# Rescheduling the layer-1 front pipeline around the edge-window, key-table and count preparation on the SP, PE, ACT and DVE queues

A Trainium2 kernel in raw Bass, reviewed for correctness before it was run.

## The reference

~~~python
import numpy as np
import jax
import jax.numpy as jnp
def _softmax(x, axis=-1):
    return jax.nn.softmax(x, axis=axis)
def _gelu(x):
    return jax.nn.gelu(x, approximate=True)
def _silu(x):
    return jax.nn.silu(x)
def _sigmoid(x):
    return jax.nn.sigmoid(x)
def _layernorm(x, axis=-1, eps=1e-05):
    m = jnp.mean(x, axis=axis, keepdims=True)
    v = jnp.var(x, axis=axis, keepdims=True)
    return (x - m) / jnp.sqrt(v + eps)
def _scatter_add(tgt, idx, src, axis=0):
    return tgt.at[idx].add(src)
def _segment_sum(src, seg, n):
    return jax.ops.segment_sum(src, seg, n)
kernel_name = 'mk_gnn_ffn_d1_gnn_r32_de2da1'
def setup_inputs(seed: int=0):
    np.random.seed(seed)
    _w = jnp.asarray
    def _rec_inputs():
        import jax
        import jax.numpy as jnp
        _gk = jax.random.key(seed)
        x = -0.0003713 + 1 * jax.random.normal(jax.random.fold_in(_gk, 1), (3125, 256), jnp.float32)
        _s = jax.random.randint(jax.random.fold_in(_gk, 2), (25000,), 0, 3125, jnp.int32)
        _d = jax.random.randint(jax.random.fold_in(_gk, 3), (25000,), 0, 3125, jnp.int32)
        _loop = jnp.arange(3125, dtype=jnp.int32)
        src = jnp.concatenate([_s, _d, _loop])
        dst = jnp.concatenate([_d, _s, _loop])
        _o = jnp.argsort(dst, stable=True)
        src = src[_o]
        dst = dst[_o]
        return (x, src, dst)
    x, src, dst = _rec_inputs()
    def _L0_gnn_setup():
        import jax, jax.numpy as jnp
        import numpy as np
        N_NODES = 50000
        N_EDGES = 25000
        D_IN = 256
        D_HID = 256
        D_OUT = 256
        EPS = 1e-12
        def _sage_conv(x, src, dst, W_proj, b_proj, W_l, b_l, W_r):
            n = x.shape[0]
            xp = jax.nn.relu(x @ W_proj + b_proj)
            msg_sum = jax.ops.segment_sum(xp[src], dst, num_segments=n)
            cnt = jax.ops.segment_sum(jnp.ones_like(dst, dtype=x.dtype), dst, num_segments=n)
            aggr = msg_sum / jnp.maximum(cnt, 1.0)[:, None]
            out = aggr @ W_l + b_l + x @ W_r
            norm = jnp.linalg.norm(out, axis=-1, keepdims=True)
            return out / jnp.maximum(norm, EPS)
        key = jax.random.key(seed)
        ks = jax.random.split(key, 12)
        s = 1.0 / np.sqrt(D_IN)
        sh = 1.0 / np.sqrt(D_HID)
        inp = {'node_emb': jax.random.normal(ks[0], (N_NODES, D_IN), dtype=jnp.float32), 'edge_index': jax.random.randint(ks[1], (2, N_EDGES), 0, N_NODES, dtype=jnp.int64), 'W_proj1': jax.random.uniform(ks[2], (D_IN, D_IN), jnp.float32, -s, s), 'b_proj1': jax.random.uniform(ks[3], (D_IN,), jnp.float32, -s, s), 'W_l1': jax.random.uniform(ks[4], (D_IN, D_HID), jnp.float32, -s, s), 'b_l1': jax.random.uniform(ks[5], (D_HID,), jnp.float32, -s, s), 'W_r1': jax.random.uniform(ks[6], (D_IN, D_HID), jnp.float32, -s, s), 'W_proj2': jax.random.uniform(ks[7], (D_HID, D_HID), jnp.float32, -sh, sh), 'b_proj2': jax.random.uniform(ks[8], (D_HID,), jnp.float32, -sh, sh), 'W_l2': jax.random.uniform(ks[9], (D_HID, D_OUT), jnp.float32, -sh, sh), 'b_l2': jax.random.uniform(ks[10], (D_OUT,), jnp.float32, -sh, sh), 'W_r2': jax.random.uniform(ks[11], (D_HID, D_OUT), jnp.float32, -sh, sh)}
        return inp
    _L0_gnn_all = _L0_gnn_setup()
    _L0_gnn_in = {k: v for k, v in _L0_gnn_all.items() if k in ('W_proj1', 'b_proj1', 'W_l1', 'b_l1', 'W_r1', 'W_proj2', 'b_proj2', 'W_l2', 'b_l2', 'W_r2')}
    del _L0_gnn_all
    def _L0_ffn_setup():
        import jax, jax.numpy as jnp
        import numpy as np
        DIM = 256
        H = 8
        D = 64
        G = 64
        INNER = H * D
        SCALE = D ** (-0.5)
        key = jax.random.key(seed)
        ks = jax.random.split(key, 12)
        B, N = (4, 512)
        x = jax.random.normal(ks[0], (B, N, DIM), dtype=jnp.float32)
        s = lambda fan_in: 1.0 / np.sqrt(fan_in)
        W_fx = jax.random.normal(ks[1], (DIM, INNER), dtype=jnp.float32) * s(DIM)
        b_fx = jnp.zeros((INNER,), dtype=jnp.float32)
        W_x = jax.random.normal(ks[2], (DIM, INNER), dtype=jnp.float32) * s(DIM)
        b_x = jnp.zeros((INNER,), dtype=jnp.float32)
        A = jax.random.normal(ks[3], (G, D), dtype=jnp.float32)
        Q, _ = jnp.linalg.qr(A.T)
        W_slice = Q[:, :G].astype(jnp.float32)
        b_slice = jnp.zeros((G,), dtype=jnp.float32)
        W_q = jax.random.normal(ks[4], (D, D), dtype=jnp.float32) * s(D)
        W_k = jax.random.normal(ks[5], (D, D), dtype=jnp.float32) * s(D)
        W_v = jax.random.normal(ks[6], (D, D), dtype=jnp.float32) * s(D)
        W_out = jax.random.normal(ks[7], (INNER, DIM), dtype=jnp.float32) * s(INNER)
        b_out = jnp.zeros((DIM,), dtype=jnp.float32)
        temperature = jnp.ones((1, H, 1, 1), dtype=jnp.float32) * 0.5
        return {'x': x, 'W_fx': W_fx, 'b_fx': b_fx, 'W_x': W_x, 'b_x': b_x, 'W_slice': W_slice, 'b_slice': b_slice, 'W_q': W_q, 'W_k': W_k, 'W_v': W_v, 'W_out': W_out, 'b_out': b_out, 'temperature': temperature}
    _L0_ffn_all = _L0_ffn_setup()
    _L0_ffn_in = {k: v for k, v in _L0_ffn_all.items() if k in ('W_fx', 'b_fx', 'W_x', 'b_x', 'W_slice', 'b_slice', 'W_q', 'W_k', 'W_v', 'W_out', 'b_out', 'temperature')}
    del _L0_ffn_all
    return {'x': x, 'src': src, 'dst': dst, 'L0_gnn_W_proj1': _L0_gnn_in['W_proj1'], 'L0_gnn_b_proj1': _L0_gnn_in['b_proj1'], 'L0_gnn_W_l1': _L0_gnn_in['W_l1'], 'L0_gnn_b_l1': _L0_gnn_in['b_l1'], 'L0_gnn_W_r1': _L0_gnn_in['W_r1'], 'L0_gnn_W_proj2': _L0_gnn_in['W_proj2'], 'L0_gnn_b_proj2': _L0_gnn_in['b_proj2'], 'L0_gnn_W_l2': _L0_gnn_in['W_l2'], 'L0_gnn_b_l2': _L0_gnn_in['b_l2'], 'L0_gnn_W_r2': _L0_gnn_in['W_r2'], 'L0_ffn_W_fx': _L0_ffn_in['W_fx'], 'L0_ffn_b_fx': _L0_ffn_in['b_fx'], 'L0_ffn_W_x': _L0_ffn_in['W_x'], 'L0_ffn_b_x': _L0_ffn_in['b_x'], 'L0_ffn_W_slice': _L0_ffn_in['W_slice'], 'L0_ffn_b_slice': _L0_ffn_in['b_slice'], 'L0_ffn_W_q': _L0_ffn_in['W_q'], 'L0_ffn_W_k': _L0_ffn_in['W_k'], 'L0_ffn_W_v': _L0_ffn_in['W_v'], 'L0_ffn_W_out': _L0_ffn_in['W_out'], 'L0_ffn_b_out': _L0_ffn_in['b_out'], 'L0_ffn_temperature': _L0_ffn_in['temperature']}
def reference(x, src, dst, L0_gnn_W_proj1, L0_gnn_b_proj1, L0_gnn_W_l1, L0_gnn_b_l1, L0_gnn_W_r1, L0_gnn_W_proj2, L0_gnn_b_proj2, L0_gnn_W_l2, L0_gnn_b_l2, L0_gnn_W_r2, L0_ffn_W_fx, L0_ffn_b_fx, L0_ffn_W_x, L0_ffn_b_x, L0_ffn_W_slice, L0_ffn_b_slice, L0_ffn_W_q, L0_ffn_W_k, L0_ffn_W_v, L0_ffn_W_out, L0_ffn_b_out, L0_ffn_temperature):
    import jax
    import jax.numpy as jnp
    def _L0_gnn_ref(node_emb, edge_index, W_proj1, b_proj1, W_l1, b_l1, W_r1, W_proj2, b_proj2, W_l2, b_l2, W_r2):
        import jax, jax.numpy as jnp
        import numpy as np
        N_NODES = 50000
        N_EDGES = 25000
        D_IN = 256
        D_HID = 256
        D_OUT = 256
        EPS = 1e-12
        def _sage_conv(x, src, dst, W_proj, b_proj, W_l, b_l, W_r):
            n = x.shape[0]
            xp = jax.nn.relu(x @ W_proj + b_proj)
            msg_sum = jax.ops.segment_sum(xp[src], dst, num_segments=n)
            cnt = jax.ops.segment_sum(jnp.ones_like(dst, dtype=x.dtype), dst, num_segments=n)
            aggr = msg_sum / jnp.maximum(cnt, 1.0)[:, None]
            out = aggr @ W_l + b_l + x @ W_r
            norm = jnp.linalg.norm(out, axis=-1, keepdims=True)
            return out / jnp.maximum(norm, EPS)
        src, dst = (edge_index[0], edge_index[1])
        h = _sage_conv(node_emb, src, dst, W_proj1, b_proj1, W_l1, b_l1, W_r1)
        h = jax.nn.relu(h)
        out = _sage_conv(h, src, dst, W_proj2, b_proj2, W_l2, b_l2, W_r2)
        return out
    def _L0_ffn_ref(x, W_fx, b_fx, W_x, b_x, W_slice, b_slice, W_q, W_k, W_v, W_out, b_out, temperature):
        import jax, jax.numpy as jnp
        import numpy as np
        DIM = 256
        H = 8
        D = 64
        G = 64
        INNER = H * D
        SCALE = D ** (-0.5)
        B, N, _ = x.shape
        fx_mid = (x @ W_fx + b_fx).reshape(B, N, H, D).transpose(0, 2, 1, 3)
        x_mid = (x @ W_x + b_x).reshape(B, N, H, D).transpose(0, 2, 1, 3)
        temp = jnp.clip(temperature, 0.1, 5.0)
        slice_weights = jax.nn.softmax((x_mid @ W_slice + b_slice) / temp, axis=-1)
        slice_norm = slice_weights.sum(axis=2)
        slice_token = jnp.einsum('bhnc,bhng->bhgc', fx_mid, slice_weights)
        slice_token = slice_token / (slice_norm[..., None] + 1e-05)
        q = slice_token @ W_q
        k = slice_token @ W_k
        v = slice_token @ W_v
        attn = jax.nn.softmax(jnp.einsum('bhgc,bhkc->bhgk', q, k) * SCALE, axis=-1)
        out_slice = jnp.einsum('bhgk,bhkc->bhgc', attn, v)
        out_x = jnp.einsum('bhgc,bhng->bhnc', out_slice, slice_weights)
        out_x = out_x.transpose(0, 2, 1, 3).reshape(B, N, INNER)
        return out_x @ W_out + b_out
    edge_index = jnp.stack([src, dst])
    x = x + _L0_gnn_ref(_layernorm(x, axis=-1), edge_index, L0_gnn_W_proj1, L0_gnn_b_proj1, L0_gnn_W_l1, L0_gnn_b_l1, L0_gnn_W_r1, L0_gnn_W_proj2, L0_gnn_b_proj2, L0_gnn_W_l2, L0_gnn_b_l2, L0_gnn_W_r2)
    x = x + _L0_ffn_ref(_layernorm(x, axis=-1)[None], L0_ffn_W_fx, L0_ffn_b_fx, L0_ffn_W_x, L0_ffn_b_x, L0_ffn_W_slice, L0_ffn_b_slice, L0_ffn_W_q, L0_ffn_W_k, L0_ffn_W_v, L0_ffn_W_out, L0_ffn_b_out, L0_ffn_temperature)[0]
    return x
_drawn_inputs = setup_inputs
def setup_inputs(seed=0):
    import zlib
    import numpy as np
    out = dict(_drawn_inputs(seed))
    spreads = {'L0_ffn_b_fx': (0.0, 0.1),
     'L0_ffn_b_x': (0.0, 0.8),
     'L0_ffn_b_slice': (0.0, 0.8),
     'L0_ffn_b_out': (0.0, 0.1),
     'L0_ffn_temperature': (0.5, 0.6)}
    factors = {'L0_gnn_W_proj1': 8.0,
     'L0_gnn_b_proj1': 30.955,
     'L0_gnn_W_l1': 5.762,
     'L0_gnn_b_l1': 59.761,
     'L0_gnn_W_proj2': 5.268,
     'L0_ffn_W_x': 8.0,
     'L0_ffn_W_slice': 8.0,
     'L0_ffn_W_q': 8.0,
     'L0_ffn_W_k': 8.0,
     'L0_gnn_W_r1': 7.456}
    for name, (base, spread) in spreads.items():
        noise = np.random.default_rng([zlib.crc32(name.encode()), seed]).standard_normal(out[name].shape)
        drawn = base * np.exp(spread * noise) if base else spread * noise
        out[name] = jnp.asarray(drawn.astype(out[name].dtype))
    for name, factor in factors.items():
        out[name] = (out[name] * factor).astype(out[name].dtype)
    return out
~~~

## The kernel before

This version passed the check below.

Parts that the change does not touch are left out, as marked.

~~~python
from contextlib import ExitStack
import concourse.bass as bass
from concourse import mybir
ALU = mybir.AluOpType
ACT = mybir.ActivationFunctionType
AX_X = mybir.AxisListType.X
F32 = mybir.dt.float32
F16 = mybir.dt.float16
I32 = mybir.dt.int32
U32 = mybir.dt.uint32
P = 128
C = 256
KC = C // P
class Chain:
    def __init__(self, eng, sem):
        self.eng, self.sem, self.n, self.done = eng, sem, 0, 0
    def link(self, ins):
        ins.then_inc(self.sem, 1)
        self.n += 1
        self.eng.wait_ge(self.sem, self.done + self.n)
    def loop(self, passes, per):
        self.done = passes * per
        self.start, self.per = self.n, per
    def end(self, passes):
        assert self.n == self.start + self.per, (self.n - self.start, self.per)
        self.n, self.done = self.start + passes * self.per, 0
def kernel_body(nc, x, src, dst, Wp1, bp1, Wl1, bl1, Wr1, Wp2, bp2, Wl2, bl2, Wr2,
                        W_fx, b_fx, W_xT, b_xT, W_slice, b_slice, W_q, W_k, W_v, W_out, b_out,
                        temperature, out):
    N = x.shape[0]
    E = src.shape[0]
    TN = 125
    T = N // TN
    D5 = 5
    Q = N // D5
    WIN = P
    COARSE = 512
    ROW = E // TN
    KEYS = T * D5
    CT = 4
    CN = CT * TN
    CH = T // CT
    H, G = temperature.shape[1], W_slice.shape[1]
    D = W_slice.shape[0]
    INNER = H * D
    EPS_LN, EPS_NORM, EPS_SLICE = 1e-5, 1e-12, 1e-5
    SCALE = D ** -0.5
    assert T * TN == N and Q * D5 == N and ROW * TN == E and CH * CT + 1 == T and TN == 5 * T
    assert C == 2 * P and H * G == 4 * P and D == 64 and G == 64
    SUB = 4
    GC = CN // D5 // SUB
    GROUPS = CH * GC + TN // D5 // SUB + 1
    assert GC * SUB * D5 == CN and (GROUPS - 1) * SUB + 1 == Q and GC == T
    OH_SLOT = [q % 3 for q in range(GC - 1)] + [1]
    OH_AGE = [4, 2, 4] + [3] * (GC - 4) + [2]
    BANK = [2 + q % 2 for q in range(GC)]
    BANK_AGE = [1, 3] + [2] * (GC - 2)
    LEAD = 10
    TURN_AT, PROJECT_AT, WL_AT = 14, 18, 23
    LAST_AT = [8, 12, 16, 21]
    EARLY = T - 6
    EARLY_GROUPS = {n: [g for g in range(LEAD) if g * (T + 2 - EARLY) // LEAD == n - EARLY] for n in range(EARLY, T + 2)}
    HG = H * G
    PAIRS = HG // P
    R = 4
    RG = 5
    ROUNDS = ROW // RG
    GT = 5
    assert ROUNDS * RG == ROW and E % N == 0 and T % GT == 0
    g_sum_dram = nc.dram_tensor("g_sum_scratch", (T, TN, 2 * C), F32, kind="Internal").ap()
    g_y_dram = nc.dram_tensor("g_y_scratch", (N, 2 * C), F16, kind="Internal").ap()
    wxs_dram = nc.dram_tensor("wxs_scratch", (P, KC, HG), F32, kind="Internal").ap()
    bxs_dram = nc.dram_tensor("bxs_scratch", (1, HG), F32, kind="Internal").ap()
    xr2_dram = nc.dram_tensor("xr2_scratch", (T, TN, C), F32, kind="Internal").ap()
    xr_dram = nc.dram_tensor("xr_scratch", (T, TN, C), F32, kind="Internal").ap()
    xp_dram = nc.dram_tensor("xp_scratch", (N, 2 * C), F16, kind="Internal").ap()
    x1_dram = nc.dram_tensor("x1_scratch", (T, TN, C), F32, kind="Internal").ap()
    cnt_dram = nc.dram_tensor("cnt_scratch", (N,), F32, kind="Internal").ap()
# ... lines 79 to 81 left out
    with ExitStack() as ctx:
        def sb(name, shape, dt=F32):
            return ctx.enter_context(nc.sbuf_tensor(name, shape, dt))
        def sem(name):
            return ctx.enter_context(nc.semaphore(name))
# ... lines 87 to 89 left out
        ps = ctx.enter_context(nc.psum_tensor("ps", [P, 8, 512], F32))
# ... lines 91 to 128 left out
        thr = r.take([TN, TN])
        base5 = r.take([TN, 5])
        own = r.take([TN, T])
        rowmax = r.take([TN, 1])
# ... lines 133 to 142 left out
        coarse = r.take([TN, COARSE], I32)
        coarse_f = r.take([TN, COARSE])
        below5 = r.take([TN, 5])
        start5 = r.take([TN, 5])
        start5_i = r.take([TN, 5, 8], I32)
# ... lines 148 to 157 left out
        junk25 = r.take([TN, T, WIN], F16)
        junk5 = r.take([TN, 5, COARSE], F16)
        cnt = r.take([TN, T])
        cnt_row = r.take([TN, 1])
# ... lines 162 to 301 left out
        LAST = T - 1
        @block.sync
        def _(sp):
# ... lines 305 to 310 left out
                for w, d in ((wp, Wp), (wr, Wr), (wl, Wl)):
                    sp.dma_start(w[:, :, :], d.rearrange("(k p) c -> p k c", p=P)).then_inc(done, 16)
                sp.dma_start(bias_p[:, :], bp.rearrange("(k p) -> p k", p=P), allow_slow_non_contiguous=True).then_inc(done, 16)
                sp.dma_start(bias_l[:, :], bl.rearrange("(a c) -> a c", a=1).to_broadcast([P, C])).then_inc(done, 16)
            sp.dma_start(rows, dst.rearrange("(p k) -> p k", k=ROW)).then_inc(rows_in, 16)
            load_x(0, 0)
            load_x(1, 1)
            load_layer(Wp1, Wr1, Wl1, bp1, bl1, weights_in)
            sp.dma_start(temp, temperature.rearrange("a h b c -> a (h b c)")).then_inc(fold_in, 16)
            sp.dma_start(wxT, W_xT).then_inc(fold_in, 16)
            sp.dma_start(wsl, W_slice).then_inc(fold_in, 16)
            sp.dma_start(bxT, b_xT).then_inc(fold_in, 16)
            sp.dma_start(bsl, b_slice.rearrange("(a g) -> a g", a=1)).then_inc(fold_in, 16)
            sp.wait_ge(xn_ready, 1)
            load_x(2, 0)
            sp.wait_ge(xn_ready, 2)
            load_x(3, 1)
            sp.wait_ge(xn_ready, 3)
            load_x(4, 0)
            store_xr(0, 0)
            def load_and_store(i, par):
                t, m = 2 * i + 6 - par, 2 * i + 2 - par
                sp.wait_ge(xn_ready, 2 * i + 5 - par)
                load_x(t, par)
                store_xr(m, par)
            with sp.Fori(0, 2) as i:
                load_and_store(i, 1)
                load_and_store(i, 0)
            sp.wait_ge(fold_ready, 2)
            sp.dma_start(wxs_dram, wxs_o).then_inc(fold_stored, 16)
            sp.dma_start(bxs_dram, bxs_o.rearrange("a h g -> a (h g)")).then_inc(fold_stored, 16)
            with sp.Fori(2, 5) as i:
                load_and_store(i, 1)
                load_and_store(i, 0)
            sp.wait_ge(cnt_rows_ready, 1)
            sp.dma_start(cnt_dram.rearrange("(p c) -> p c", c=T), cnt).then_inc(cnt_out, 16)
            with sp.Fori(5, (T - 5) // 2) as i:
                load_and_store(i, 1)
                load_and_store(i, 0)
            for m in range(T - 4, T):
                store_xr(m, m % 2)
            sp.wait_ge(cnt_out, 16)
            sp.dma_start(rcnt[0:TN, :], cnt_dram.rearrange("(t p) -> p t", p=TN), allow_slow_non_contiguous=True).then_inc(cnt_in, 16)
            def load_xr(k, n, j, first, chunk=0):
                if not first:
                    if k == 0:
                        sp.wait_ge(x_turned[1], n - CT + 1)
                    else:
                        sp.wait_ge(x1_stored[j], 16 * chunk)
                sp.dma_start(o_t[:, j, :], (xr_dram, xr2_dram)[k][bass.ds(n, 1)].rearrange("a p c -> p (a c)")).then_inc(xr_loaded[k][j], 16)
            sp.wait_ge(x_turned[0], T)
            sp.wait_ge(xn_ready, T)
            sp.wait_ge(xr_stored[0][0], 16 * (T // 2 + 1))
            sp.wait_ge(xr_stored[0][1], 16 * (T // 2))
            for j in range(CT):
                load_xr(0, j, j, True)
            sp.wait_ge(y_done[0], T)
            sp.wait_ge(xr_done[0], T)
            sp.wait_ge(xr_ready[0], T)
            sp.wait_ge(xpT_ready[0], T)
            load_layer(Wp2, Wr2, Wl2, bp2, bl2, w2_in)
            with sp.Fori(1, CH) as ch:
                for j in range(CT):
                    load_xr(0, CT * ch + j, j, False)
            load_xr(0, LAST, 0, False)
            sp.wait_ge(agg_done[0], T)
            y_all = xp_dram.rearrange("(t p) c -> p t c", p=TN)
            for piece in range(3):
# ... lines 379 to 432 left out
        def _(pool):
# ... lines 434 to 436 left out
            pool.iota(thr, [[T, TN]], base=0, channel_multiplier=0, **small).then_inc(consts, 1)
            pool.iota(base5, [[D5, 5]], base=0, channel_multiplier=T, **small)
            pool.iota(own, [[1, T]], base=0, channel_multiplier=T, **small).then_inc(consts, 1)
            pool.affine_select(out=ident[:, :], in_=ones, compare_op=ALU.is_equal, fill=0.0, base=0,
# ... lines 441 to 446 left out
            pool.wait_ge(r0_ready, 1)
            pool.indirect_dma_start(picked, None, dst.rearrange("(p k) -> p k", k=ROW),
                                    bass.IndirectOffsetOnAxis(ap=r0_i.bitcast(U32), axis=0)).then_inc(row_in, 16)
            dst_1, src_1 = dst.rearrange("(e a) -> e a", a=1), src.rearrange("(e a) -> e a", a=1)
            pool.wait_ge(start_ready, 1)
            pool.indirect_dma_start(coarse, None, dst_1,
                                    bass.IndirectOffsetOnAxis(ap=start_i.bitcast(U32), axis=0)).then_inc(coarse_in, 16)
            pool.wait_ge(fine_ready, 1)
            for i in range(5):
                at = bass.IndirectOffsetOnAxis(ap=start5_i[:, i, 0:1].bitcast(U32), axis=0)
                pool.indirect_dma_start(win_d[:, i, :], None, dst_1, at).then_inc(win_in[i], 16)
                pool.indirect_dma_start(win_s[:, i, :], None, src_1, at).then_inc(win_in[i], 16)
            def general_tables(k):
                pool.dma_start(g_src[:, 0:ROW], src.rearrange("(p k) -> p k", k=ROW)).then_inc(g_tables_in, 16)
# ... lines 461 to 485 left out
            def general_gathers(k):
                table = g_y_dram if k == 0 else xp_dram
                def sweep(s_):
                    chunk = (T // GT) * k + s_
                    def group(i, slot):
# ... lines 491 to 493 left out
                        pool.tensor_copy(g_idx[:, (slot + 1) % RG, 0:1], g_src[:, bass.ds(RG * i + slot + 1, 1)]
                                         ).then_inc(g_idx_ready, 1)
                        pool.indirect_dma_start(g_rows[:, slot, :], None, table,
                                                bass.IndirectOffsetOnAxis(ap=g_idx[:, slot, 0:1].bitcast(U32), axis=0)
                                                ).then_inc(g_in[slot], 16)
# ... lines 499 to 583 left out
        def _(pe):
# ... lines 585 to 615 left out
                if not isinstance(n, int) or n >= 2:
                    times_wl(0, n - 2, par)
                if not isinstance(n, int) or 1 <= n <= T:
                    project(0, n - 1, 1 - par)
            def count(g, q):
                q %= GC
                bank, slot = BANK[q], OH_SLOT[q]
                pe.wait_ge(oh_ready, g + 1)
                if not isinstance(g, int) or g >= BANK_AGE[q]:
                    pe.wait_ge(stored, g - BANK_AGE[q] + 1)
                for a in range(SUB):
                    last = pe.matmul(ps[:, bank, a * KEYS:(a + 1) * KEYS], oh_low[:, slot * 2 + a // 2, :, a % 2],
                                     oh_key[:, slot * 2 + a // 2, :, a % 2], start=True, stop=True)
                last.then_inc(built, 1)
            pe.wait_ge(consts, 3)
            pe.wait_ge(step_ready, 1)
            pe.matmul(ps[0:TN, 3, 0:1], step, ones[0:TN, 0:1], start=True, stop=True).then_inc(r0_done, 1)
            front(0, 0)
            pe.wait_ge(weights_in, 16 * 5)
            for n in range(1, 5):
                front(n, n % 2)
            pe.wait_ge(fold_in, 16 * 5)
            for kc in range(KC):
                for h in range(H):
                    last = pe.matmul(ps[:, kc, h * G:(h + 1) * G], wxT[:, h, kc * P:(kc + 1) * P], wsl, start=True, stop=True)
            for h in range(H):
                last = pe.matmul(ps[0:1, 2, h * G:(h + 1) * G], bxT[:, h:h + 1], wsl, start=True, stop=True)
            last.then_inc(fold_done, 1)
            pe.wait_ge(rt_row, 1)
            pe.wait_ge(r0_ready, 1)
            pe.matmul(ps[:, 3, :], ones[0:1, :], rtemp_row.rearrange("a h g -> a (h g)"), start=True, stop=True).then_inc(rt_done, 1)
            for n in range(5, 11):
                front(n, n % 2)
            pe.wait_ge(fold_ready, 2)
            pe.wait_ge(keys_ready, 1)
            for i in range(5):
                if i >= 3:
                    pe.wait_ge(tables_ready, 2 * (i - 2))
                pe.transpose(ps[:, i % 3, 0:TN], key_f[:, i, :], ident[0:TN, 0:TN])
                pe.transpose(ps[:, i % 3, P:P + TN], low_f[:, i, :], ident[0:TN, 0:TN]).then_inc(turned, 1)
            front(11, 1)
            front(12, 0)
            with pe.Fori(0, (EARLY - 13) // 2) as i:
                front(2 * i + 13, 1)
                front(2 * i + 14, 0)
            pe.wait_ge(rt_ready, 1)
            pe.wait_ge(cnt_rows_ready, 1)
            pe.matmul(ps[0:1, 3, 0:1], cnt_row, ones[0:TN, 0:1], start=True, stop=True).then_inc(total_done, 1)
            pe.wait_ge(covered_ready, 1)
            pe.wait_ge(tables_ready, 10)
            for n in range(EARLY, T + 2):
                front(n, n % 2)
                for g in EARLY_GROUPS[n]:
                    count(g, g)
            pe.wait_ge(lo_ready[0], T)
            pe.wait_ge(xr_ready[0], T)
            is_covered = pe.value_load(covered[0:1, 0:1], min_val=0, max_val=1)
            def sum_tile(k, ch, j, general, steps):
                n = CT * ch + j
                if not isinstance(n, int) or n >= 2:
                    pe.wait_ge(sq_done[k], n - 1)
                if k == 0 and not general:
                    pe.wait_ge(stored, GC * ch + -(-T * (j + 1) // SUB) if not isinstance(n, int) or n < LAST else GROUPS)
                if general:
                    pe.wait_ge(g_sum_in[j], 16 * (ch + 1 + k * (CH + (j == 0))))
                    pe.matmul(ps[0:TN, j % 2, :], ident[0:TN, 0:TN], g_ring[0:TN, j, :], start=True, stop=True).then_inc(agg_done[k], 1)
                for t in range(T):
                    if not general:
                        if k == 1 and isinstance(n, int) and n == 0:
                            if t == LAST:
                                pe.wait_ge(lo_ready[1], T)
                            elif t % 8 == 0:
                                pe.wait_ge(y_in2[t // 8], 16)
                        last = pe.matmul(ps[0:TN, j % 2, :], adj[0:TN, t, bass.ds(TN * n, TN)], y[0:TN, t, :],
                                         start=(t == 0), stop=(t == LAST))
                        if t == LAST:
# ... lines 692 to 729 left out
            def layer_2(general):
                def chunk(ch, tiles=CT):
                    for j in range(tiles):
                        sum_tile(1, ch, j, general, lambda t: None)
                pe.wait_ge(sq_done[0], T)
                chunk(0)
# ... lines 736 to 884 left out
        def _(act):
# ... lines 886 to 898 left out
                    last = act.activation(xpT[:, par, mc, :], ps[:, 5, mc * TN:(mc + 1) * TN], ACT.Relu, bias=bias_p[:, mc:mc + 1])
                last.then_inc(xpT_ready[k], 1)
            def high(k, n, to):
                act.wait_ge(y_done[k], n + 1)
                act.activation(to, ps[0:TN, 6, 0:C], ACT.Copy).then_inc(hi_ready[k], 1)
            def table(i, at, to):
                act.wait_ge(turned, i + 1)
                act.activation(to[:, 0:Q].rearrange("e (p i) -> e i p", i=5)[:, i, :], ps[:, i % 3, at:at + TN],
                               ACT.Copy).then_inc(tables_ready, 1)
            def front(n, par):
                if not isinstance(n, int) or n < T:
                    turned_x(0, n, par)
                if not isinstance(n, int) or n >= 2:
                    high(0, n - 2, y[0:TN, bass.ds(n - 2, 1), 0:C].rearrange("p a c -> p (a c)"))
                if not isinstance(n, int) or 1 <= n <= T:
                    projected(0, n - 1, 1 - par)
                if not isinstance(n, int) or n + 2 < T:
                    std_of(n + 2, par)
            def store_counts(g, q):
                act.wait_ge(built, g + 1)
                if isinstance(g, int) and g == GROUPS - 1:
                    act.activation(adj[:, :, N - D5:N], ps[:, BANK[q % GC], 0:KEYS].rearrange("p (s d) -> p s d", s=T),
                                   ACT.Copy).then_inc(stored, 1)
                    return
                act.activation(adj[:, :, bass.ds(g * SUB * D5, SUB * D5)].rearrange("p s (q d) -> p q s d", q=SUB),
                               ps[:, BANK[q % GC], 0:SUB * KEYS].rearrange("p (q s d) -> p q s d", q=SUB, s=T),
                               ACT.Copy).then_inc(stored, 1)
            act.wait_ge(consts, 4)
            act.wait_ge(weights_in, 16 * 5)
            std_of(0, 0)
            std_of(1, 1)
            for n in range(11):
                front(n, n % 2)
            for i in range(5):
                table(i, 0, key_t)
                table(i, P, low_t)
            front(11, 1)
            front(12, 0)
            with act.Fori(0, (EARLY - 13) // 2) as i:
                front(2 * i + 13, 1)
                front(2 * i + 14, 0)
            act.wait_ge(cnt_out, 16)
            act.wait_ge(fold_stored, 32)
            act.wait_ge(total_done, 1)
            act.wait_ge(rt_ready, 1)
            for n in range(EARLY, T + 2):
                front(n, n % 2)
                for g in EARLY_GROUPS[n]:
                    store_counts(g, g)
            def squares(k, n, j):
                act.wait_ge(o_ready[k], n + 1)
                act.activation(ps[0:TN, j % 2, 0:C], o_t[:, j, :], ACT.Square, accum_out=ss[:, j:j + 1]).then_inc(sq_done[k], 1)
            def norms(k, ch, tiles):
                act.wait_ge(sq_done[k], CT * ch + tiles)
                act.activation(nrm[:, 0:tiles], ss[:, 0:tiles], ACT.Sqrt).then_inc(nrm_ready[k], 1)
            def half_high(n, par, stores):
                if not isinstance(n, int) or n >= 2:
                    act.wait_ge(y_half_stored[par], 16 * stores)
                high(1, n, y_half[:, par, 0:C])
            def chunk(ch, groups, nexts):
                for j in range(CT):
                    for t in range(T):
                        s = T * j + t
                        if s % SUB == 0 and s // SUB < groups:
                            store_counts(GC * ch + LEAD + s // SUB, LEAD + s // SUB)
                        if t == 7 and j > 0:
                            squares(0, CT * ch + j - 1, j - 1)
                        if t == 7 and j == 0 and nexts:
                            squares(0, CT * ch - 1, CT - 1)
                            norms(0, ch - 1, CT)
                        if nexts and t == TURN_AT:
                            turned_x(1, CT * (ch - 1) + j, j % 2)
# ... lines 971 to 1051 left out
        def _(dve):
# ... lines 1053 to 1075 left out
            def add_bias(k, n, par, stores):
                dve.wait_ge(xr_done[k], n + 1)
                if later(n, 2):
                    dve.wait_ge(xr_stored[k][par], 16 * stores)
                dve.tensor_tensor(xr_o[:, par, :], ps[0:TN, 7, 0:C], bias_l[0:TN, :], ALU.add).then_inc(xr_ready[k], 1)
            def front(n, par, loads):
                if not isinstance(n, int) or n + 1 < T:
# ... lines 1083 to 1100 left out
                dve.tensor_tensor(oh_low[:, pairs], iota_low.unsqueeze(1).to_broadcast(to[0]), one[0], ALU.is_equal)
                dve.tensor_tensor(oh_key[:, pairs], iota_key.unsqueeze(1).to_broadcast(to[1]), one[1], ALU.is_equal).then_inc(oh_ready, 1)
            dve.wait_ge(consts, 2)
            dve.wait_ge(rows_in, 16)
            c.link(dve.tensor_copy(rowmax, rows[:, ROW - 1:ROW]))
            dve.tensor_scalar(step, thr, rowmax, None, ALU.is_gt).then_inc(step_ready, 1)
            row_stats_x(0, 0, 1)
            row_moments(0, 0)
            dve.wait_ge(r0_done, 1)
            c.link(dve.tensor_scalar(r0, ps[0:TN, 3, 0:1], float(TN - 1), None, ALU.min))
            dve.tensor_copy(r0_i, r0).then_inc(r0_ready, 1)
            norm_x(0, 0)
            row_stats_x(1, 1, 1)
            row_moments(1, 1)
            dve.wait_ge(weights_in, 16 * 5)
            front(0, 0, 2)
            front(1, 1, 2)
            dve.wait_ge(row_in, 16)
            c.link(dve.tensor_copy(picked_f, picked))
            c.link(dve.tensor_scalar(junk[:, 0:ROW], picked_f, own[:, 0:1], None, ALU.is_lt, ALU.add, accum_out=below))
            c.link(dve.scalar_tensor_tensor(out=start, in0=r0, scalar=float(ROW), in1=below, op0=ALU.mult, op1=ALU.add))
            c.link(dve.tensor_scalar(start_c, start, float(E - COARSE), None, ALU.min))
            dve.tensor_copy(start_i, start_c).then_inc(start_ready, 1)
            front(2, 0, 3)
            front(3, 1, 3)
            dve.wait_ge(fold_in, 16 * 5)
            c.link(dve.tensor_scalar(rtemp, temp, 0.1, 5.0, ALU.max, ALU.min))
            c.link(dve.reciprocal(rtemp, rtemp))
            dve.tensor_copy(rtemp_row, rtemp.unsqueeze(2).to_broadcast([1, H, G])).then_inc(rt_row, 1)
            dve.wait_ge(coarse_in, 16)
            c.link(dve.tensor_copy(coarse_f, coarse))
            for i in range(5):
                last = dve.tensor_scalar(junk5[:, i], coarse_f, base5[:, i:i + 1], None, ALU.is_lt, ALU.add,
                                         accum_out=below5[:, i:i + 1])
            c.link(last)
            c.link(dve.tensor_scalar(start5, below5, start_c, float(E - WIN), ALU.add, ALU.min))
            dve.tensor_copy(start5_i[:, :, 0], start5).then_inc(fine_ready, 1)
            front(4, 0, 4)
            front(5, 1, 4)
            dve.wait_ge(fold_done, 1)
            dve.wait_ge(rt_done, 1)
            dve.tensor_copy(rtemp_all, ps[:, 3, :]).then_inc(rt_ready, 1)
            dve.wait_ge(rt_ready, 1)
            for kc in range(KC):
                last = dve.tensor_tensor(wxs_o[:, kc, :], ps[:, kc, :], rtemp_all, ALU.mult)
            last.then_inc(fold_ready, 1)
            c.link(dve.tensor_tensor(bxs_t, ps[0:1, 2, :].rearrange("p (h g) -> p h g", h=H),
                                     bsl.unsqueeze(1).to_broadcast([1, H, G]), ALU.add))
            dve.tensor_tensor(bxs_o, bxs_t, rtemp_row, ALU.mult).then_inc(fold_ready, 1)
            with dve.Fori(0, 2) as i:
                c.loop(i, 4)
                front(2 * i + 6, 0, i + 5)
                front(2 * i + 7, 1, i + 5)
            c.end(2)
            for i in range(5):
                dve.wait_ge(win_in[i], 32)
            dve.tensor_scalar(hi_i, win_s, 1.0 / TN, -0.496, ALU.mult, ALU.add)
            c.link(dve.tensor_copy(win_f, win_d))
            dve.scalar_tensor_tensor(out=low_f, in0=hi_i, scalar=-float(TN), in1=win_s, op0=ALU.mult, op1=ALU.add)
            c.link(dve.tensor_tensor(dl, win_f, base5.unsqueeze(2).to_broadcast([TN, 5, WIN]), ALU.subtract))
            dve.tensor_scalar(ge0, dl, 0.0, None, ALU.is_ge)
            c.link(dve.scalar_tensor_tensor(out=pair_f, in0=hi_i, scalar=float(D5), in1=dl, op0=ALU.mult, op1=ALU.add))
            c.link(dve.scalar_tensor_tensor(out=valid, in0=dl, scalar=float(D5), in1=ge0, op0=ALU.is_lt, op1=ALU.mult))
            dve.scalar_tensor_tensor(out=key_f, in0=pair_f, scalar=1.0, in1=valid, op0=ALU.add, op1=ALU.mult).then_inc(keys_ready, 1)
            front(10, 0, 7)
            front(11, 1, 7)
            for i in range(5):
                for d in range(D5):
                    col = D5 * i + d
                    last = dve.tensor_scalar(junk25[:, col, :], win_f[:, i], own[:, col:col + 1], None, ALU.is_equal, ALU.add,
                                             accum_out=cnt[:, col:col + 1])
            c.link(last)
            dve.tensor_reduce(cnt_row, cnt, AX_X, ALU.add).then_inc(cnt_rows_ready, 1)
            front(12, 0, 8)
            with dve.Fori(0, (EARLY - 13) // 2) as i:
                c.loop(i, 4)
                front(2 * i + 13, 1, i + 8)
                front(2 * i + 14, 0, i + 9)
            c.end((EARLY - 13) // 2)
            dve.wait_ge(total_done, 1)
            dve.tensor_scalar(covered[0:1, 0:1], ps[0:1, 3, 0:1], float(E), None, ALU.is_equal).then_inc(covered_ready, 1)
            dve.wait_ge(consts, 4)
            dve.wait_ge(tables_ready, 10)
            for n in range(EARLY, T + 2):
                front(n, n % 2, (n + 2) // 2 + 1)
                for g in EARLY_GROUPS[n]:
                    one_hots(g, g)
            dve.wait_ge(cnt_in, 16)
            c.link(dve.tensor_scalar(rcnt[0:TN, :], rcnt[0:TN, :], 1.0, None, ALU.max))
            dve.reciprocal(rcnt[0:TN, :], rcnt[0:TN, :]).then_inc(rcnt_ready, 1)
            dve.wait_ge(rcnt_ready, 1)
            is_covered = dve.value_load(covered[0:1, 0:1], min_val=0, max_val=1)
            def general_one_hots(k):
                def sweep(s_):
                    chunk, rel = (T // GT) * k + s_, (T // GT + 1) * k + s_
                    def group(i, slot):
                        kk = RG * i + slot
                        dve.wait_ge(g_rel_ready, rel + 1)
                        dve.wait_ge(g_free, ROW * chunk + kk + 1)
                        dve.tensor_scalar(g_oh[:, slot, :], g_iota, g_rel[:, bass.ds(kk, 1)], None, ALU.is_equal).then_inc(g_oh_ready, 1)
                    with dve.Fori(0, ROUNDS) as i:
                        for slot in range(RG):
                            group(i, slot)
                    dve.wait_ge(g_oh_ready, ROW * chunk + ROW)
                    dve.tensor_scalar(g_rel, g_rel, -float(GT * TN), None, ALU.add).then_inc(g_rel_ready, 1)
                    dve.wait_ge(g_swept, chunk + 1)
                    if not isinstance(chunk, int) or chunk > 0:
                        dve.wait_ge(g_sum_out, 16 * chunk)
                    dve.tensor_copy(g_sum, ps[0:TN, 0:GT, :]).then_inc(g_sum_ready, 1)
                if k:
                    dve.wait_ge(g_rel_ready, T // GT + 1)
                    dve.wait_ge(stored, GROUPS)
                    dve.wait_ge(g_tables_in, 64)
                    dve.tensor_copy(g_dst, g_dst_i).then_inc(g_dst_ready, 1)
                    dve.wait_ge(g_dst_ready, 1)
                    dve.wait_ge(g_iota_ready, 2)
                dve.tensor_copy(g_rel, g_dst).then_inc(g_rel_ready, 1)
                sweep(0)
                with dve.Fori(1, T // GT) as s_:
# ... lines 1220 to 1222 left out
            with dve.Else():
# ... lines 1224 to 1228 left out
                with dve.Fori(0, E // N) as s_:
                    g.loop(s_, T + 1)
                    dve.wait_ge(g_all_in, 16 * s_ + 16)
                    dve.tensor_copy(g_all, g_all_i).then_inc(g_all_used, 1)
                    dve.wait_ge(g_all_used, s_ + 1)
                    for t in range(T):
                        g.link(dve.tensor_scalar(g_eq, g_all, g_node[:, t:t + 1], None, ALU.is_equal, ALU.add,
                                                 accum_out=g_part[:, t:t + 1]))
                    g.link(dve.tensor_tensor(g_cnt, g_cnt, g_part, ALU.add))
                g.end(E // N)
                g.link(dve.tensor_scalar(g_cnt, g_cnt, 1.0, None, ALU.max))
                g.link(dve.reciprocal(rcnt[0:TN, :], g_cnt))
                dve.wait_ge(g_iota_ready, 1)
                general_one_hots(0)
            dve.nop()
            def combine(k, ch, j, n):
                dve.wait_ge(agg_done[k], n + 1)
                dve.wait_ge(xr_loaded[k][j], 16 * (ch + 1))
                for half in range(KC):
                    last = dve.scalar_tensor_tensor(out=o_t[:, j, :], in0=ps[0:TN, j % 2, half * C:(half + 1) * C],
                                                    scalar=rcnt[0:TN, bass.ds(n, 1)], in1=o_t[:, j, :],
                                                    op0=ALU.mult, op1=ALU.add)
                    if half == 0:
                        c.link(last)
                last.then_inc(o_ready[k], 1)
            def finish(k, ch, tiles):
                dve.wait_ge(nrm_ready[k], ch + 1)
                c.link(dve.tensor_scalar(nrm[:, 0:tiles], nrm[:, 0:tiles], EPS_NORM, None, ALU.max))
                c.link(dve.reciprocal(inv[:, 0:tiles], nrm[:, 0:tiles]))
                for j in range(tiles):
                    if k == 0:
                        dve.tensor_scalar(o_t[:, j, :], o_t[:, j, :], inv[:, j:j + 1], 0.0, ALU.mult, ALU.max).then_inc(h_ready, 1)
                    else:
                        dve.wait_ge(res_loaded[j], 16 * (ch + 1))
                        dve.scalar_tensor_tensor(out=o_t[:, j, :], in0=o_t[:, j, :], scalar=inv[:, j:j + 1], in1=x_res[:, j, :],
                                                 op0=ALU.mult, op1=ALU.add).then_inc(x1_ready, 1)
                        if j > 0:
                            row_stats(ch, j - 1)
# ... lines 1267 to 1294 left out
            with dve.Fori(2, CH - 1) as ch:
                c.loop(ch - 2, CT + 2)
                chunk(ch, GC, True)
            c.end(CH - 3)
            chunk(CH - 1, GROUPS - GC * (CH - 1) - LEAD, True)
            combine(0, CH - 1, CT - 1, CT * CH - 1)
# ... lines 1301 to 1327 left out
            with dve.Fori(1, CH) as ch:
                c.loop(ch - 1, CT + 2)
                chunk_2(ch)
            c.end(CH - 1)
            combine(1, CH - 1, CT - 1, CT * CH - 1)
            finish(1, CH - 1, CT)
# ... lines 1334 to 1337 left out
            s2 = stats2[0:TN]
            c.link(dve.tensor_tensor(mean2, s2[:, :, 1], s2[:, :, 4], ALU.add))
            c.link(dve.tensor_tensor(half2, s2[:, :, 1], s2[:, :, 4], ALU.subtract))
            c.link(dve.tensor_tensor(var2, s2[:, :, 2], s2[:, :, 5], ALU.add))
            c.link(dve.tensor_scalar(mean2, mean2, 0.5, None, ALU.mult))
            c.link(dve.tensor_tensor(half2, half2, half2, ALU.mult))
            c.link(dve.tensor_scalar(var2, var2, 1.0 / C, EPS_LN, ALU.mult, ALU.add))
            dve.scalar_tensor_tensor(out=var2, in0=half2, scalar=0.25, in1=var2, op0=ALU.mult, op1=ALU.add).then_inc(var2_ready, 1)
            dve.wait_ge(std2_ready, 1)
            c.link(dve.reciprocal(rstd2, std2))
# ... lines 1348 to 1361 left out
            def sums(t, j):
                e = f_e[:, j, :].rearrange("p (h g) -> p h g", h=H)
                dve.wait_ge(exp_ready, t + 1)
                c.link(dve.tensor_reduce(f_sm[:, j, :], e, AX_X, ALU.add))
                dve.reciprocal(f_rs[:, j, :], f_sm[:, j, :]).then_inc(rs_ready, 1)
            normed(0, 0, True, 1)
# ... lines 1368 to 1374 left out
            with dve.Fori(1, CH) as i:
                c.loop(i - 1, 2 * R)
                for j in range(R):
                    normed(R * i + j + 1, (j + 1) % R, False, i + 1 + (j + 1) // R)
                    softmax(R * i + j, j, False)
                    sums(R * i + j, j)
            c.end(CH - 1)
            softmax(LAST, 0, False)
            sums(LAST, 0)
            dve.wait_ge(s_done, T)
            c.link(dve.tensor_scalar(sn_e, ps[:, 0:PAIRS, C], EPS_SLICE, None, ALU.add))
            c.link(dve.reciprocal(sn_inv, sn_e))
            for k in range(PAIRS):
                last = dve.tensor_scalar(s_sb[:, k, 0:C + 1], ps[:, k, 0:C + 1], sn_inv[:, k:k + 1], None, ALU.mult)
            last.then_inc(mid_dve, 1)
            dve.wait_ge(mid_pe, 1)
# ... lines 1391 to 1400 left out
            dve.wait_ge(mid_act, 4)
            c.link(dve.tensor_reduce(a_s, a_e, AX_X, ALU.add))
            c.link(dve.reciprocal(a_r, a_s))
            dve.tensor_tensor(a_w, a_e, a_r.unsqueeze(2).to_broadcast([G, H, G]), ALU.mult).then_inc(mid_dve, 1)
# ... lines 1405 to 1415 left out
            def finish(t, par, stores, loads):
                dve.wait_ge(out_done, t + 1)
                dve.wait_ge(out_in[par], 16 * loads)
                if not isinstance(t, int) or t >= 2:
                    dve.wait_ge(out_stored[par], 16 * stores)
                dve.tensor_tensor(y_o[:, par, :], ps[0:TN, par, 0:C], y_in[:, par, :], ALU.add).then_inc(out_ready, 1)
            dve.wait_ge(wT_ready, T)
            stage(0, 0, True)
# ... lines 1424 to 1433 left out
def kernel(**inputs):
# ... lines 1435 to 1439 left out
    def give(name, a):
        a = np.ascontiguousarray(a)
        arrays[f"in_{name}"] = a
        args[name] = nc.dram_tensor(f"in_{name}", a.shape, mybir.dt.from_np(a.dtype), kind="ExternalInput").ap()
# ... lines 1444 to 1454 left out
    out = nc.dram_tensor("out_0", inputs["x"].shape, F32, kind="ExternalOutput").ap()
# ... lines 1456 to 1459 left out
~~~

## The change

The change spreads the layer-1 front stages (load, normalise, turn, project, multiply by W_l) between the steps that prepare the edge tables, so that no engine idles while another builds windows, keys and counts. PE and ACT run one front stage per key-table transpose, and DVE runs one per block of five count columns. SP moves its store of the counts two trips later to match. In the early-group section DVE builds its one-hots before the front stage of the same step, and runs of unrolled front stages on PE and ACT become hardware loops.

~~~diff
--- before.py
+++ after.py
@@ -338,14 +338,14 @@
                 load_and_store(i, 0)
             sp.wait_ge(fold_ready, 2)
             sp.dma_start(wxs_dram, wxs_o).then_inc(fold_stored, 16)
             sp.dma_start(bxs_dram, bxs_o.rearrange("a h g -> a (h g)")).then_inc(fold_stored, 16)
-            with sp.Fori(2, 5) as i:
+            with sp.Fori(2, 7) as i:
                 load_and_store(i, 1)
                 load_and_store(i, 0)
             sp.wait_ge(cnt_rows_ready, 1)
             sp.dma_start(cnt_dram.rearrange("(p c) -> p c", c=T), cnt).then_inc(cnt_out, 16)
-            with sp.Fori(5, (T - 5) // 2) as i:
+            with sp.Fori(7, (T - 5) // 2) as i:
                 load_and_store(i, 1)
                 load_and_store(i, 0)
             for m in range(T - 4, T):
                 store_xr(m, m % 2)
@@ -643,22 +643,22 @@
             last.then_inc(fold_done, 1)
             pe.wait_ge(rt_row, 1)
             pe.wait_ge(r0_ready, 1)
             pe.matmul(ps[:, 3, :], ones[0:1, :], rtemp_row.rearrange("a h g -> a (h g)"), start=True, stop=True).then_inc(rt_done, 1)
-            for n in range(5, 11):
-                front(n, n % 2)
+            front(5, 1)
+            with pe.Fori(0, 3) as i:
+                front(2 * i + 6, 0)
+                front(2 * i + 7, 1)
+            front(12, 0)
             pe.wait_ge(fold_ready, 2)
             pe.wait_ge(keys_ready, 1)
             for i in range(5):
                 if i >= 3:
                     pe.wait_ge(tables_ready, 2 * (i - 2))
                 pe.transpose(ps[:, i % 3, 0:TN], key_f[:, i, :], ident[0:TN, 0:TN])
                 pe.transpose(ps[:, i % 3, P:P + TN], low_f[:, i, :], ident[0:TN, 0:TN]).then_inc(turned, 1)
-            front(11, 1)
-            front(12, 0)
-            with pe.Fori(0, (EARLY - 13) // 2) as i:
-                front(2 * i + 13, 1)
-                front(2 * i + 14, 0)
+                front(13 + i, (13 + i) % 2)
+            front(18, 0)
             pe.wait_ge(rt_ready, 1)
             pe.wait_ge(cnt_rows_ready, 1)
             pe.matmul(ps[0:1, 3, 0:1], cnt_row, ones[0:TN, 0:1], start=True, stop=True).then_inc(total_done, 1)
             pe.wait_ge(covered_ready, 1)
@@ -926,18 +926,18 @@
             act.wait_ge(consts, 4)
             act.wait_ge(weights_in, 16 * 5)
             std_of(0, 0)
             std_of(1, 1)
-            for n in range(11):
+            for n in range(3):
                 front(n, n % 2)
+            with act.Fori(0, 5) as i:
+                front(2 * i + 3, 1)
+                front(2 * i + 4, 0)
             for i in range(5):
                 table(i, 0, key_t)
+                front(13 + i, (13 + i) % 2)
                 table(i, P, low_t)
-            front(11, 1)
-            front(12, 0)
-            with act.Fori(0, (EARLY - 13) // 2) as i:
-                front(2 * i + 13, 1)
-                front(2 * i + 14, 0)
+            front(18, 0)
             act.wait_ge(cnt_out, 16)
             act.wait_ge(fold_stored, 32)
             act.wait_ge(total_done, 1)
             act.wait_ge(rt_ready, 1)
@@ -1128,15 +1128,18 @@
             c.link(dve.reciprocal(rtemp, rtemp))
             dve.tensor_copy(rtemp_row, rtemp.unsqueeze(2).to_broadcast([1, H, G])).then_inc(rt_row, 1)
             dve.wait_ge(coarse_in, 16)
             c.link(dve.tensor_copy(coarse_f, coarse))
-            for i in range(5):
+            for i in range(2):
+                last = dve.tensor_scalar(junk5[:, i], coarse_f, base5[:, i:i + 1], None, ALU.is_lt, ALU.add,
+                                         accum_out=below5[:, i:i + 1])
+            front(4, 0, 4)
+            for i in range(2, 5):
                 last = dve.tensor_scalar(junk5[:, i], coarse_f, base5[:, i:i + 1], None, ALU.is_lt, ALU.add,
                                          accum_out=below5[:, i:i + 1])
             c.link(last)
             c.link(dve.tensor_scalar(start5, below5, start_c, float(E - WIN), ALU.add, ALU.min))
             dve.tensor_copy(start5_i[:, :, 0], start5).then_inc(fine_ready, 1)
-            front(4, 0, 4)
             front(5, 1, 4)
             dve.wait_ge(fold_done, 1)
             dve.wait_ge(rt_done, 1)
             dve.tensor_copy(rtemp_all, ps[:, 3, :]).then_inc(rt_ready, 1)
@@ -1157,35 +1160,31 @@
             dve.tensor_scalar(hi_i, win_s, 1.0 / TN, -0.496, ALU.mult, ALU.add)
             c.link(dve.tensor_copy(win_f, win_d))
             dve.scalar_tensor_tensor(out=low_f, in0=hi_i, scalar=-float(TN), in1=win_s, op0=ALU.mult, op1=ALU.add)
             c.link(dve.tensor_tensor(dl, win_f, base5.unsqueeze(2).to_broadcast([TN, 5, WIN]), ALU.subtract))
+            front(10, 0, 7)
             dve.tensor_scalar(ge0, dl, 0.0, None, ALU.is_ge)
             c.link(dve.scalar_tensor_tensor(out=pair_f, in0=hi_i, scalar=float(D5), in1=dl, op0=ALU.mult, op1=ALU.add))
             c.link(dve.scalar_tensor_tensor(out=valid, in0=dl, scalar=float(D5), in1=ge0, op0=ALU.is_lt, op1=ALU.mult))
             dve.scalar_tensor_tensor(out=key_f, in0=pair_f, scalar=1.0, in1=valid, op0=ALU.add, op1=ALU.mult).then_inc(keys_ready, 1)
-            front(10, 0, 7)
-            front(11, 1, 7)
             for i in range(5):
+                front(11 + i, (11 + i) % 2, (13 + i) // 2 + 1)
                 for d in range(D5):
                     col = D5 * i + d
                     last = dve.tensor_scalar(junk25[:, col, :], win_f[:, i], own[:, col:col + 1], None, ALU.is_equal, ALU.add,
                                              accum_out=cnt[:, col:col + 1])
             c.link(last)
             dve.tensor_reduce(cnt_row, cnt, AX_X, ALU.add).then_inc(cnt_rows_ready, 1)
-            front(12, 0, 8)
-            with dve.Fori(0, (EARLY - 13) // 2) as i:
-                c.loop(i, 4)
-                front(2 * i + 13, 1, i + 8)
-                front(2 * i + 14, 0, i + 9)
-            c.end((EARLY - 13) // 2)
+            for n in range(16, EARLY):
+                front(n, n % 2, (n + 2) // 2 + 1)
             dve.wait_ge(total_done, 1)
             dve.tensor_scalar(covered[0:1, 0:1], ps[0:1, 3, 0:1], float(E), None, ALU.is_equal).then_inc(covered_ready, 1)
             dve.wait_ge(consts, 4)
             dve.wait_ge(tables_ready, 10)
             for n in range(EARLY, T + 2):
-                front(n, n % 2, (n + 2) // 2 + 1)
                 for g in EARLY_GROUPS[n]:
                     one_hots(g, g)
+                front(n, n % 2, (n + 2) // 2 + 1)
             dve.wait_ge(cnt_in, 16)
             c.link(dve.tensor_scalar(rcnt[0:TN, :], rcnt[0:TN, :], 1.0, None, ALU.max))
             dve.reciprocal(rcnt[0:TN, :], rcnt[0:TN, :]).then_inc(rcnt_ready, 1)
             dve.wait_ge(rcnt_ready, 1)
~~~

## The check

The check is the build for the chip, then a run in the instruction-level simulator with its race detector on. The run must end, and the outputs must be finite and agree with the reference within bounds. The ways it can end:

A. it passes
B. a data race: two accesses to the same memory (SBUF, PSUM or DRAM) that nothing orders, a PSUM bank conflict among them
C. a semaphore race: a wait that different increments can meet, or an increment or clear that is not ordered with a wait and can change what the wait sees
D. deadlock or hang: instructions wait on each other for ever, whether the build finds the cycle, the simulator stops, or the run times out
E. NaN or inf turns up in an output or on the way
F. wrong values: finite, but they differ from the reference by more than the check allows
G. a read of memory that was never written or still holds another tile's data, or an access out of bounds
H. the build refuses the kernel: no space, an operand or instruction that the hardware rules do not allow, or a check of the builder such as low-precision accumulation
I. the chip stops the program with an error

## The review, before the run

Constants: T = 25, EARLY = 19, GC = 25, GROUPS = 157, LEAD = 10. Some helper bodies are not shown. Their dependences are inferred from the visible calls and from the old schedule, which passed.

**Coverage of front(n), n = 0..26.**
- PE runs 0, 1–4, 5, loop 6–11, 12, 13–17, 18, then 19–26.
- ACT runs 0–2, loop 3–12, 13–17, 18, then 19–26.
- DVE runs 0–3, 4, 5, loop 6–9, 10, 11–15, 16–18, then 19–26.
- Each stage occurs once, in order, with the right parity. DVE's `(13 + i) // 2 + 1` gives 7, 8, 8, 9, 9 for tiles 13–17, which matches loads per parity.
- ACT's loop starts at n = 3. `projected` then starts at tile 2 and `high` at tile 1, so a depth-2 reuse guard is already valid there.

**SP against DVE (deadlock).**
- SP runs `Fori(2, 7)` before `cnt_rows_ready`. Trip i = 6 loads tiles 17 and 18 and stores xr 13 and 14.
- Its last needs are `xn_ready` >= 17 and xr tile 14. Both come from DVE front(15), which precedes `cnt_row`.
- DVE front(15) needs tile 17, which is loaded before the count wait. front(16) needs tile 18, also loaded before it.
- Leaving the split at `Fori(2, 5)` would have hung, because tile 15 would sit behind the count wait. The move to 7 is the required partner.
- The second loop covers i = 7..9, so the last load is tile 24.

**Key tables, PE against ACT (least trusted).**
- PE order: transposes i into bank i % 3, then front(13 + i). ACT order: key(i), front(13 + i), low(i).
- At i = 3 PE reuses bank 0 after `tables_ready` >= 2, meaning key(0) and low(0). At i = 4 it waits for 4.
- ACT reaches low(0) after front(13) and low(1) after front(14). PE has already issued both of those fronts, so there is no cycle.
- While low(i) is pending, PE writes only the next two banks. The Trainium skill's PSUM page forbids two engines in one bank and quadrant, and this rotation respects it.
- Visible front banks are 5, 6 and 7. Old code already overlapped fronts with banks 0–3, so the turn bank does not collide either.
- PE front(12) now precedes the `keys_ready` wait and needs xn tile 12 from DVE front(11). DVE signals keys before that and has no direct wait for the transposes until `tables_ready` >= 10, after front(18).

**Fold and bank 3.** PE still waits `fold_ready` >= 2 before overwriting banks 0–2, `rt_ready` before the total matmul, and `covered_ready` before count(1) uses bank 3.

**Total and scratch reuse.**
- PE front(18) needs at most DVE front(17). DVE front(18) can complete before DVE waits `total_done`.
- ACT still waits `cnt_out`, `fold_stored`, `total_done` and `rt_ready` before writing `adj`. If the preparation scratch overlays `adj`, every preparation access is still behind these.

**DVE chain.**
- front(4) splits the `junk5` loop. `last` is the fifth instruction, so `c.link(last)` covers all five `below5` columns by in-order completion.
- The skill's VectorE page says the DRAIN does not make a same-engine read after write safe, and names a semaphore among what removes the stale read. `dl` is linked before front(10), and `pair_f` and `valid` keep their links.
- The remaining `c.loop(i, 4)` holds two fronts, as before. The removed loop's links become static counts.

**One-hots before front.**
- Early groups by step are 0,1 | 2 | 3 | 4 | 5,6 | 7 | 8 | 9 for n = 19..26.
- one_hots(3) at n = 21 is the first slot reuse, needing `built` >= 1. count(0) follows PE front(19), which needs xn tile 19 from DVE front(18).
- one_hots(6) at n = 23 needs count(3) from n = 21. one_hots(9) at n = 26 needs count(6) from n = 23. All lag behind finished DVE fronts.
- Bank reuse is still guarded by `stored`.

**Numerics and shapes.** No arithmetic, operand or layout changes. Only order and loop form differ.

The remaining risk is a dependence inside a hidden front helper, or a scratch overlay not shown.

Chances: A 90%, B 3%, C 1%, D 4%, E 0.5%, F 0.5%, G 0.5%, H 0.5%, I 0%.

Forecast: A

## The result

The version passed the check.

## An earlier try

An earlier version of this change deadlocked:

~~~text
DeadlockException: Deadlock detected!
simulate(): machine quiescent with 16 timeline(s) still parked — deadlock:
  core 0 I-1350: parked on DeviceAcquire { device: Engine { engine: PE, component: WAIT_STAGE }, role: OTHER, parts: DeviceParts { mask: 65535, mode: 0 } }
  core 0 I-1350: parked on SemWait { wait: SyncWait { sync_type: semaphore, id: 181, ant_name: Some("lo_ready0"), wait_mode: sem_ge_imm, wait_value: Some(12), wait_reg: None }, receive_overhead_ns: 29 }
  core 0 I-1351: parked on DeviceAcquire { device: Engine { engine: PE, component: WAIT_STAGE }, role: OTHER, parts: DeviceParts { mask: 65535, mode: 0 } }
  core 0 I-1353: parked on DeviceAcquire { device: Engine { engine: PE, component: WAIT_STAGE }, role: OTHER, parts: DeviceParts { mask: 65535, mode: 0 } }
  core 0 I-167: parked on SemWait { wait: SyncWait { sync_type: semaphore, id: 129, ant_name: Some("cnt_rows_ready"), wait_mode: sem_ge_imm, wait_value: Some(1), wait_reg: None }, receive_overhead_ns: 0 }
  core 0 I-519: parked on SemWait { wait: SyncWait { sync_type: semaphore, id: 131, ant_name: Some("covered_ready"), wait_mode: sem_ge_imm, wait_value: Some(1), wait_reg: None }, receive_overhead_ns: 8 }
[cut]
~~~

From that version to this one:

~~~diff
--- before.py
+++ after.py
@@ -333,24 +333,24 @@
                 sp.wait_ge(xn_ready, 2 * i + 5 - par)
                 load_x(t, par)
                 store_xr(m, par)
             with sp.Fori(0, 2) as i:
                 load_and_store(i, 1)
                 load_and_store(i, 0)
             sp.wait_ge(fold_ready, 2)
             sp.dma_start(wxs_dram, wxs_o).then_inc(fold_stored, 16)
             sp.dma_start(bxs_dram, bxs_o.rearrange("a h g -> a (h g)")).then_inc(fold_stored, 16)
-            with sp.Fori(2, 5) as i:
+            with sp.Fori(2, 7) as i:
                 load_and_store(i, 1)
                 load_and_store(i, 0)
             sp.wait_ge(cnt_rows_ready, 1)
             sp.dma_start(cnt_dram.rearrange("(p c) -> p c", c=T), cnt).then_inc(cnt_out, 16)
-            with sp.Fori(5, (T - 5) // 2) as i:
+            with sp.Fori(7, (T - 5) // 2) as i:
                 load_and_store(i, 1)
                 load_and_store(i, 0)
             for m in range(T - 4, T):
                 store_xr(m, m % 2)
             sp.wait_ge(cnt_out, 16)
             sp.dma_start(rcnt[0:TN, :], cnt_dram.rearrange("(t p) -> p t", p=TN), allow_slow_non_contiguous=True).then_inc(cnt_in, 16)
             def load_xr(k, n, j, first, chunk=0):
                 if not first:
                     if k == 0:
~~~

## Which parts matter

Each of these was run through the same check:

- the change without its part at lines 342 to 342 (from `with sp.Fori(2, 5) as i:`) of the kernel before: deadlocked ("DeadlockException: Deadlock detected! / simulate(): machine quiescent with 16 timeline(s) still parked — deadlock: /   core 0 I-1350: parked on DeviceAcquire { device: Engine { engine: PE, component: WAIT_STAGE }, role: OTHER, parts: DeviceParts { mask: 65535, mode: 0 } }")
- the change without its part at lines 347 to 648 (from `with sp.Fori(5, (T - 5) // 2) as i:`) of the kernel before: deadlocked ("DeadlockException: Deadlock detected! / simulate(): machine quiescent with 7 timeline(s) still parked — deadlock: /   core 0 I-10085: parked on SemWait { wait: SyncWait { sync_type: semaphore, id: 175, ant_name: Some("xr_ready0"), wait_mode: sem_ge_reg, wait_value: None, wait_reg: Some("SP_tmp_156") }, receive_overhead_ns: 0 }")
- the change without its part at lines 1132 to 1138 (from `for i in range(5):`) of the kernel before: passed the check

## Why

**SP count wait against the loads.** The earlier try decides this part. In the code after the change, DVE raises `cnt_rows_ready` only after the loop that contains `front(11 + i, (11 + i) % 2, (13 + i) // 2 + 1)`, so fronts 11 to 15 precede the signal. The third argument counts loads of one parity: front(13) asks for 8 loads of the odd parity, and the eighth odd tile is 15. Front(15) likewise needs tile 17.

`load_and_store` loads tile `2 * i + 6 - par`. `Fori(2, 5)` ends with tile 14 and `Fori(2, 7)` ends with tile 18. After the loop comes `sp.wait_ge(cnt_rows_ready, 1)`.

- The earlier try kept `Fori(2, 5)` and `Fori(5, …)`. SP stood at `cnt_rows_ready` with tile 15 still behind it in its own order. DVE's front(13) stood ahead of the signal and needed that tile. The trace shows a wait on `cnt_rows_ready` parked, and PE parked on `lo_ready0` at 12. Only the two SP loop bounds differ from the passing version, so they decide.
- By the same count `Fori(2, 6)` would stop at tile 16, short of tile 17, and should also hang (not run).
- The last trip of `Fori(2, 7)` waits for `xn_ready` 17. Tile 0 is normalised alone and front(n) appears to add tile n + 1, so front(15) delivers it, ahead of the signal. No cycle returns from this side.

**Two loops that must meet.** Leaving out only the first bound gives `Fori(2, 5)` then `Fori(7, …)`. That keeps the cycle and also drops trips 5 and 6; it deadlocked. Leaving out lines 347 to 648 restores two things at once. SP repeats trips 5 and 6, and PE runs fronts 5 to 10 and then 13 onward, with 11 and 12 missing. It deadlocked with SP parked on `xr_ready0`; the run does not separate the two.

**Transposes against table reads.** PE issues transpose pair i and then `front(13 + i, …)`. ACT runs key(i), the same front, then low(i). PE returns to bank 0 at i = 3 behind `pe.wait_ge(tables_ready, 2 * (i - 2))` = 2, which is key(0) and low(0). ACT reaches low(0) after its front(13), whose PE half was issued before PE's wait at i = 3. A PE order with front(13) after that wait would close a cycle (not run).

**Keys before front(12).** PE now runs front(12) before `pe.wait_ge(keys_ready, 1)`. DVE raises `keys_ready` before front(11), and its first direct wait on the tables is `dve.wait_ge(tables_ready, 10)`, after front(18). So nothing DVE must do for front(12) waits for a key or low transpose.

**One-hots before the front.** The groups are 0, 1 at n = 19, then 2, 3, 4, then 5, 6 at n = 23, then 7, 8, 9. One-hot 3 at n = 21 is the first to reuse a slot and needs count 0, which PE issues at n = 19. DVE has finished front(20) by then. The old order also passed, in the kernel before; the swap was not left out on its own.

**DVE chain.** `c.link(last)` still covers the fifth `junk5` instruction, with front(4) before the third. The run with the old, unsplit loop also passed, so this part is not needed for correctness.

**Not settled.** The bodies of most front helpers, the slot wait inside `one_hots` and the scratch layout are not visible, so those orders are inferred from calls, counts and the pass. The deadlock trace is cut, so not every parked instruction is placed.

## On a chip

The Trainium skill's PSUM page says two engines in one bank and quadrant at the same time raise an error and can spoil data, so the bank 0 to 2 rotation between PE and ACT depends on the semaphore waits counted above. Whether the new interleaving is faster rests on nothing shown: no timing was printed.

## The review in hindsight

The forecast was right. The step that decided it was the SP bullet: "Leaving the split at Fori(2, 5) would have hung, because tile 15 would sit behind the count wait." The earlier try is that version, and it deadlocked with a wait on `cnt_rows_ready` parked. The review found the hazard by turning the loop bounds into tile numbers on SP and the `loads` argument into tile numbers on DVE, then placing both against the signal.

It also checked the opposite direction, that the longer SP loop waits for nothing behind the signal: "Both come from DVE front(15), which precedes `cnt_row`." For xr tile 14 that rests on a helper body that is not shown, as the review's opening admits. The chain analysis of the front(4) split agrees with the pass; the run that undid the split passed too, so it shows only that the split was not needed. The one-hot and transpose arguments agree with the pass but no separate run tests them.

## What to carry to other kernels

When work that needs loaded tiles is moved ahead of a signal, look for a loading queue that waits for that signal, and count the last tile it loads before the wait against the last tile the moved work needs. Here that was tile 14 against tile 17, and the build that left it so deadlocked. Where one loop is cut in two around a wait, move both bounds together and recount the trips on every engine that shares the stages: undoing only some of these matching edits also deadlocked.
